# A change to a kernel

A Trainium2 kernel in Tile. Each change is traced through the code before it is run; then its result is given, and at the end why.

## The inputs

From the reference program:

~~~python
kernel_name = 'mk_adaln_d1_jaxref_r4_69b49a'
~~~

The reference program's inputs, by name, type and shape:

~~~text
L0_attn_out: float32 [4, 2048, 256]
L0_attn_Ww: float32 [256, 256]
L0_attn_Wr: float32 [256, 256]
L0_attn_decay: float32 [4]
L0_attn_log_alpha: float32 [4]
L0_ffn_w1_w: float32 [1024, 256]
L0_ffn_w1_s: float32 [1024]
L0_ffn_w2_w: float32 [1024, 256]
L0_ffn_w2_s: float32 [1024]
L0_ffn_h1_w: float32 [1024, 1024]
L0_ffn_h1_s: float32 [1024]
L0_ffn_h2_w: float32 [1024, 1024]
L0_ffn_h2_s: float32 [1024]
L0_ffn_w3_w: float32 [256, 1024]
L0_ffn_w3_s: float32 [256]
L0_c: float32 [4, 256]
L0_wmod: float32 [256, 1536]
~~~

## The kernel

This version passes the check below. Parts that the changes do not touch are left out, as marked.

~~~python
from contextlib import ExitStack, contextmanager
import numpy as np
import concourse.bass as bass
import concourse.tile as tile
from concourse import mybir
from concourse._compat import with_exitstack
F32 = mybir.dt.float32
FR = mybir.dt.float32r
BF = mybir.dt.bfloat16
U16 = mybir.dt.uint16
I32 = mybir.dt.int32
AF = mybir.ActivationFunctionType
ALU = mybir.AluOpType
AX = mybir.AxisListType
PSUM = bass.MemoryType.PSUM
DRAM = bass.MemoryType.DRAM
P = 128
C = 64
K = 32
IDENT = 0
KEPT = 128
DIFF, STRICT, PROW, TAIL = (KEPT + n for n in (0, 64, 128, 192))
NCONST = KEPT + 193
# ... lines 24 to 34 left out
def over(ap, dim, n):
    shape = list(ap.shape)
    shape.insert(dim, n)
    return ap.unsqueeze(dim).to_broadcast(shape)
class Engine:
    def __init__(self, eng):
        self.eng, self.last = eng, None
    def __getattr__(self, name):
        make = getattr(self.eng, name)
        def call(*args, **kwargs):
            made = make(*args, **kwargs)
            self.last = made.ins
            return made
        return call
@with_exitstack
def adaln_block_kernel(ctx: ExitStack, tc: tile.TileContext, x_in, ww, wr, decay, log_alpha, w1, w2, h1, h2, w3, scol,
                       s3, c_t, wmod, consts, out):
    nc = tc.nc
    B, T, D = x_in.shape
    H = decay.shape[0]
    HID = w1.shape[1]
    NK, NH = D // P, HID // P
    NS = T // C
    NP = NS // 2
    N = 2 * B * C
    EPS = 1e-5
# ... lines 61 to 63 left out
    def stage():
        with ExitStack() as stack:
            for e in engines:
                if e.last is not None:
                    stack.enter_context(tc.issue_after(e.last))
            yield
    cp = ctx.enter_context(tc.tile_pool(name="const", bufs=1))
    ps2 = ctx.enter_context(tc.tile_pool(name="ps2", bufs=2, space=PSUM))
    ps1 = ctx.enter_context(tc.tile_pool(name="ps1", bufs=1, space=PSUM))
    pf = ctx.enter_context(tc.tile_pool(name="pf", bufs=3, space=PSUM))
    dp = ctx.enter_context(tc.tile_pool(name="dram", bufs=1, space=DRAM))
    kept = cp.tile([P, KEPT], F32, name="kept")
    ident = kept[:, IDENT:IDENT + P]
    wwT = cp.tile([P, NK, D], F32, name="wwT")
    wrT = cp.tile([P, 2, NK, D], F32, name="wrT")
    sc = cp.tile([P, 4, NH], F32, name="sc")
    LT = cp.tile([P, 4, C], F32, name="LT")
    NLT = cp.tile([P, 4, C], F32, name="NLT")
    gpT = cp.tile([P, 2, C], F32, name="gpT")
    gtail = cp.tile([P, H], F32, name="gtail")
    gC = cp.tile([P, 2], F32, name="gC")
    mod = cp.tile([P, 6, 2, D], F32, name="mod")
    half = cp.tile([P, 8], F32, name="half")
    SA, CA, GA, SB, CB, GB = range(6)
    fw1 = cp.tile([P, NK, HID], FR, name="fw1")
    fw2 = cp.tile([P, NK, HID], FR, name="fw2")
    fw3 = cp.tile([P, NH, D], FR, name="fw3")
    flag = cp.tile([1, 1], I32, name="flag")
    ys = [cp.tile([P, 2, D], F32, name=f"y{n}") for n in range(6)]
    rks = [cp.tile([P, 2, D], F32, name=f"rk{n}") for n in range(2)]
    keys = [cp.tile([P, 2, 2, 2, C + 1], F32, name=f"keys{n}") for n in range(2)]
    vs = [cp.tile([P, 2, D], F32, name=f"v{n}") for n in range(2)]
    rkgs = [cp.tile([P, 2, 2, 2, C], F32, name=f"rkg{n}") for n in range(2)]
    xn0 = rkgs[0].rearrange("q p n b t -> q (p n b t)").rearrange("q (n d) -> q n d", n=2)
    wkgs = [cp.tile([P, 2, D], F32, name=f"wkg{n}") for n in range(2)]
    hid = cp.tile([P, 2, D], F32, name="hid")
    IT = cp.tile([P, 2, 8, C], F32, name="IT")
    E = cp.tile([P, 2, 8, C], F32, name="E")
    S = cp.tile([P, 2, 4, C], F32, name="S")
    U = cp.tile([P, K, K], F32, name="U")
    Z = cp.tile([P, 16, K], F32, name="Z")
    Dm = cp.tile([P, 2, 8, K], F32, name="Dm")
    firsts = xn0, Dm.rearrange("q s u i -> q (s u i)").rearrange("q (n d) -> q n d", n=2)
    d1 = dp.tile([4, 2, 8, K, K], F32, name="d1")
    d2 = dp.tile([K, 4, 2, 8, K], F32, name="d2")
    fhs = [dp.tile([NH, P, NH, P], F32, name=f"fh{n}") for n in range(2)]
# ... lines 110 to 113 left out
    ap = ctx.enter_context(tc.tile_pool(name="att", bufs=1))
    st = ctx.enter_context(tc.tile_pool(name="stats", bufs=2))
    def move(out, in_):
        sp.dma_start(out=out, in_=in_)
    def heads(t):
        return t.rearrange("q n (a d) -> q (n a) d", d=C)
    def load(s):
        for b in range(2):
            move(out=ys[s % 6][C * b:C * b + C], in_=x_in[b::2, s * C:(s + 1) * C, :].rearrange("q t d -> t q d"))
    def moments(s, tag="bs"):
        x = ys[s % 6]
        mv = st.tile([P, 2, 2], F32, tag="mv" + tag, name="mv", bufs=2)
        for n in range(2):
            bs = st.tile([P, 6], F32, tag="bs", name="bs")
            dve.bn_stats(bs, x[:, n, :])
            dve.bn_aggr(mv[:, n, :], bs)
        rs = st.tile([P, 2], F32, tag="rs" + tag, name="rs", bufs=2)
        dve.tensor_scalar(rs, mv[:, :, 1], EPS, None, ALU.add)
        pool.tensor_tensor(rs, rs, half[:, 0:2], ALU.pow)
        return mv, rs
    def modulated(to, s, got, shift, scale):
        x, (mv, rs) = ys[s % 6], got
        for n in range(2):
            dve.scalar_tensor_tensor(to[:, n, :], x[:, n, :], mv[:, n, 0:1], mod[:, scale, n, :], ALU.subtract, ALU.mult)
        for n in range(2):
            dve.scalar_tensor_tensor(to[:, n, :], to[:, n, :], rs[:, n:n + 1], mod[:, shift, n, :], ALU.mult, ALU.add)
    def local_hidden(s, hid, got):
        modulated(hid, s, got, SA, CA)
    def local_squares(hid):
        sq = ap.tile([P, 2, D], F32, tag="xn", name="sq")
        act.activation(sq, hid, AF.Square)
        return sq
    def local_sizes(sq):
        rn = st.tile([P, 8], F32, tag="rn", name="rn")
        dve.tensor_reduce(rn, heads(sq), AX.X, ALU.add)
        dve.tensor_scalar(rn, rn, 1e-24, None, ALU.max)
        pool.tensor_tensor(rn, rn, half, ALU.pow)
        return rn
    def local_units(s, hid, rn):
        pool.tensor_tensor(heads(rks[s % 2]), heads(hid), over(rn, 2, C), ALU.mult)
    def local_residual(s, hid):
        x = ys[s % 6]
        t = ap.tile([P, 2, D], F32, tag="tmp", name="gh")
        pool.tensor_tensor(t, hid, mod[:, GA], ALU.mult)
        pool.tensor_tensor(x, x, t, ALU.add)
    def local_keys(s, hid):
        key, rk = keys[s % 2], rks[s % 2]
        tp = ps2.tile([P, 2, 2, 2, P], F32, tag="a2", name="tp")
        for a, src in enumerate((hid, rk)):
            for p in range(2):
                for n in range(2):
                    pe.transpose(tp[:, a, p, n, :], src[:, n, p * P:(p + 1) * P], ident)
        k4, old = (t.rearrange("q p n b t -> q (p n b) t") for t in (key, keys[1 - s % 2]))
        if s > 0:
            act.copy(k4[:, :, 0:1], old[:, :, C:C + 1])
        act.copy(k4[:, :, 1:C + 1], tp[:, 1].rearrange("q p n (b t) -> q (p n b) t", t=C))
        hT = ap.tile([P, 2, 2, P], F32, tag="hT", name="hT")
        act.copy(hT[:, :, 0, :], tp[:, 0, :, 0, :])
        act.copy(hT[:, :, 1, :].rearrange("q p (b t) -> q p b t", t=C)[:, :, ::-1, :],
                 tp[:, 0, :, 1, :].rearrange("q p (b t) -> q p b t", t=C))
        return hT
    def local_reads(s):
        pool.tensor_tensor(rkgs[s % 2].rearrange("q p n b t -> q p (n b) t"),
                           keys[s % 2].rearrange("q p n b t -> q p (n b) t")[:, :, :, 1:C + 1], over(gpT, 2, 4), ALU.mult)
    def local_shift(s):
        rk, wkg = rks[s % 2], wkgs[s % 2]
        for b in range(2):
            if s > 0:
                move(out=wkg[C * b:C * b + 1], in_=rks[1 - s % 2][C * b + C - 1:C * b + C])
            move(out=wkg[C * b + 1:C * b + C], in_=rk[C * b:C * b + C - 1])
    def local_writes(s):
        w4 = wkgs[s % 2].rearrange("q n (a d) -> q n a d", d=C)
        pool.tensor_tensor(w4, w4, over(over(gtail, 1, 2), 3, C), ALU.mult)
    def local_values(s, hT):
        vp = ps1.tile([P, 2, D], F32, tag="a1", name="vp")
        for n in range(2):
            for k in range(NK):
                pe.matmul(vp[:, n, :], lhsT=hT[:, k, n, :], rhs=wwT[:, k, :], start=k == 0, stop=k == NK - 1)
        act.copy(vs[s % 2], vp)
    def local_grams(s, now=True):
        i, key = s % 2, keys[s % 2]
        G = ps2.tile([P, 2, 2, 256], F32, tag="a2", name="G")
        for p in range(2):
            for n in range(2):
                for h in range(2):
                    r = slice(C * h, C * h + C)
                    for b in range(2):
                        pe.matmul(G[C * b:C * b + C, h, p, n * (C + 1):(n + 1) * (C + 1)],
                                  lhsT=key[r, p, n, b, 0:C], rhs=key[r, p, n, b, :], start=True, stop=True)
        g4 = G.rearrange("q h p m -> q (h p) m")[:, :, 0:2 * (C + 1)].rearrange("q a (n t) -> q a n t", t=C + 1)
        def mask(m):
            to, at_, by = ((E, 0, NLT), (IT, 1, LT))[m]
            dve.tensor_tensor(to[:, i].rearrange("q (a n) t -> q a n t", n=2), g4[:, :, :, at_:at_ + C], over(by, 2, 2),
                              ALU.mult)
        if now:
            mask(0)
            mask(1)
        return mask
    def local_begin():
        for b in range(2):
            for k in range(2):
                r = slice(C * b + K * k, C * b + K * k + K)
                move(out=d1[2 * b + k].rearrange("s u j i -> j (s u) i"),
                     in_=E.rearrange("q s u i -> q (s u) i")[r, :, K * k:K * k + K])
        for g in range(2):
            move(out=U[C * g:C * g + C], in_=d1.rearrange("x s u j i -> (x s u) j i"))
        pool.memset(Z, 0.0)
        diag = Z.rearrange("q c i -> q (c i)")
        for g in range(2):
            pool.memset(diag[C * g:C * g + C, g::K + 2], 1.0)
    def local_inverse(j):
        n, w = j // 2 + 1, K - 1 - j
        t = ap.tile([P, 16, K], F32, tag="zt", name="zt")
        dve.tensor_tensor(t[:, 0:n, 0:w], Z[:, 0:n, j:j + 1].to_broadcast([P, n, w]), over(U[:, j, j + 1:K], 1, n),
                          ALU.mult)
        dve.tensor_tensor(Z[:, 0:n, j + 1:K], Z[:, 0:n, j + 1:K], t[:, 0:n, 0:w], ALU.add)
# ... lines 230 to 240 left out
    def local_diagonal():
        E4, D4 = (t.rearrange("q s (a n) i -> q (s a) n i", n=2) for t in (E, Dm))
        dve.transpose(D4[:, :, 0, :], E4[:, :, 0, 0:K])
        for b in range(2):
            dve.transpose(D4[C * b:C * b + K, :, 1, :], E4[C * (1 - b):C * (1 - b) + K, :, 1, 0:K])
    def local_merge1():
        yp = ps2.tile([P, 2, 512], F32, tag="a2", name="yp")
        for i in range(2):
            for u in range(8):
                for b in range(2):
                    a, e, n, m = C * b, C * (b ^ u % 2), u % 2, (4 * i + u // 2) * K
                    pe.matmul(yp[e + K:e + C, n, m:m + K], lhsT=E[a:a + K, i, u, K:C], rhs=Dm[a:a + K, i, u, :],
                              start=True, stop=True)
        Y = ap.tile([P, 2, 8, K], F32, tag="zt", name="Y")
        for b in range(2):
            r = slice(C * b + K, C * b + C)
            act.copy(Y.rearrange("q s (a n) i -> q n (s a) i", n=2)[r],
                     yp[r, :, 0:8 * K].rearrange("q n (a i) -> q n a i", i=K))
        return Y
    def local_merge2(Y):
        ep = ps1.tile([P, 2, 8, K], F32, tag="a1", name="ep")
        for i in range(2):
            for u in range(8):
                for b in range(2):
                    a = C * b
                    pe.matmul(ep[a:a + K, i, u, :], lhsT=Y[a + K:a + C, i, u, :], rhs=E[a + K:a + C, i, u, K:C],
                              start=True, stop=True)
        for b in range(2):
            r = slice(C * b, C * b + K)
            act.copy(E[r, :, :, K:C], ep[r])
    UNITS = [(p, n, h, b) for p in range(2) for n in range(2) for h in range(2) for b in range(2)]
    BY_NH = [(p, n, h, b) for p in range(2) for b in range(2) for n in range(2) for h in range(2)]
    BY_NB = [(p, n, h, b) for p in range(2) for h in range(2) for n in range(2) for b in (1, 0)]
    def at(p, h):
        return slice(P * p + C * h, P * p + C * h + C)
    def rec_state(s):
        key, rkg, v = keys[s % 2], rkgs[s % 2], vs[s % 2]
        R = ps2.tile([P, 2, 512], F32, tag="a2", name="R")
        O = ps2.tile([P, 2, 512], F32, tag="a2", name="O")
        for p, n, h, b in UNITS:
            r, m = slice(C * h, C * h + C), (2 * n + p) * C
            e = C * (b ^ n)
            pe.matmul(R[e:e + C, h, m:m + C], lhsT=key[r, p, n, b, 0:C], rhs=S[r, b, 2 * p + n, :], start=True, stop=True)
        for p, n, h, b in BY_NH:
            r, o, m = slice(C * h, C * h + C), C * (h ^ n), (2 * p + b) * C
            pe.matmul(O[o:o + C, n, m:m + C], lhsT=S[r, b, 2 * p + n, :], rhs=rkg[r, p, n, b, :], start=True, stop=True)
        by = "q n (p h e) -> q h (n p) e"
        dve.tensor_tensor(v.rearrange(by, p=2, h=2), v.rearrange(by, p=2, h=2),
                          R[:, :, 0:256].rearrange("q h (m e) -> q h m e", e=C), ALU.subtract)
        oT = ap.tile([P, 4, 2, C], F32, tag="oT", name="oT", bufs=2)
        act.copy(oT.rearrange("q (p n) b t -> q n p (b t)", n=2), O[:, :, 0:256].rearrange("q n (p c) -> q n p c", p=2))
        return oT
    def rec_values(s):
        v = vs[s % 2]
        V = ps2.tile([P, 2, 512], F32, tag="a2", name="V")
        for p, n, h, b in BY_NB:
            q, e, u = slice(C * b, C * b + C), C * (b ^ n), 4 * h + 2 * p + n
            pe.matmul(V[q, n, at(p, h)], lhsT=E[e:e + C, s % 2, u, :], rhs=v[e:e + C, n, at(p, h)], start=True, stop=True)
        vn = ap.tile([P, 2, D], F32, tag="vn", name="vn")
        act.copy(vn, V[:, :, 0:D])
        return vn
    def rec_update(s, vn, oT):
        wkg = wkgs[s % 2]
        new = ps2.tile([P, 2, 2, 256], F32, tag="a2", name="new")
        OI, SS = new[:, :, 0, :], new[:, :, 1, :]
        for p, n, h, b in UNITS:
            q, m = slice(C * b, C * b + C), (2 * p + n) * C
            pe.matmul(SS[C * h:C * h + C, b, m:m + C], lhsT=wkg[q, n, at(p, h)], rhs=vn[q, n, at(p, h)],
                      start=True, stop=True)
        for p, n, h, b in UNITS:
            q, o, u, m = slice(C * b, C * b + C), C * (h ^ n), 4 * h + 2 * p + n, (2 * p + n) * C
            pe.matmul(OI[o:o + C, b, m:m + C], lhsT=vn[q, n, at(p, h)], rhs=IT[q, s % 2, u, :], start=True, stop=True)
        for p in range(2):
            m = slice(2 * p, 2 * p + 2)
            dve.scalar_tensor_tensor(S[:, :, m, :].rearrange("q b m e -> q b (m e)"),
                                     S[:, :, m, :].rearrange("q b m e -> q b (m e)"), gC[:, p:p + 1],
                                     SS[:, :, p * P:(p + 1) * P], ALU.mult, ALU.add)
        new4 = OI.rearrange("q b (m t) -> q m b t", t=C)
        if oT is None:
            oT = ap.tile([P, 4, 2, C], F32, tag="oT", name="oT", bufs=2)
            dve.tensor_copy(oT, new4)
        else:
            dve.tensor_tensor(oT, new4, oT, ALU.add)
        return oT
    def rec_out(s, oT):
        ap_ = ps1.tile([P, 2, D], F32, tag="a1", name="ap_")
        for n in range(2):
            for p in range(2):
                pe.matmul(ap_[:, n, :], lhsT=oT[:, 2 * p + n].rearrange("q b t -> q (b t)"), rhs=wrT[:, n, p, :],
                          start=p == 0, stop=p == 1)
        return ap_
    def rec_gain(s, ap_, eng=pool):
        y = ys[s % 6]
        t = ap.tile([P, 2, D], F32, tag="ga", name="ga")
        dve.tensor_tensor(t, ap_, mod[:, GA], ALU.mult)
        eng.tensor_tensor(y, y, t, ALU.add)
    def split(to, a, eng=None):
        act.copy(to[0], a)
        (eng or dve).tensor_tensor(to[1], a, to[0].bitcast(F32), ALU.subtract)
    def ffn_norm(s, got, xn=None):
        xn = ap.tile([P, 2, D], F32, tag="xn", name="xn") if xn is None else xn
        modulated(xn, s, got, SB, CB)
        return xn
    def ffn_turn(s, xn, hs, exact):
        tp = ps1.tile([P, NK, 2, P], F32, tag="a1", name="tpf")
# ... lines 346 to 354 left out
    class Ffn:
        GATED, GELU, LAST = 16, 64, 8
        UNITS = GATED + GELU + LAST
        def __init__(self, g, hs, fp, exact):
            self.g, self.a, self.fp, self.exact = g, hs, fp, exact
            self.parts = 2 if exact else 1
            self.next, self.new, self.coming, self.todo, self.lower, self.at = None, [], [], None, [], 0
        def run(self):
            for n, _ in enumerate(self.fractions()):
                while self.lower and self.lower[0][0] <= n:
                    self.lower.pop(0)[1]()
                self.at = n + 1
                yield
        def fractions(self):
            for o in range(NH):
                yield from self.gated(o)
            for layer in range(2):
                for o in range(NH):
                    yield from self.hidden(layer, o)
            yield from self.last()
# ... lines 375 to 382 left out
        def boundary(self, n):
            left = -(n + 1 - self.GATED) % 32
            return 0.92 * left if n >= self.GATED - 4 and 0 < left < 4 else None
        def ring(self, k):
            return self.fp.tile([P, k, P], FR if self.exact else F32, tag="w", name="w", bufs=3)
        def fetch(self, src, o):
            t = self.ring(src.shape[0] // P)
            nc.sync.dma_start(out=t, in_=src[:, o:o + P].rearrange("(k p) o -> p k o", p=P))
            return t
        def acts(self, o):
            if o == 0:
                self.next = self.fp.tile([P, NH, self.parts, N], FR if self.exact else F32, tag="act", name="act")
            to = self.next[:, o, 0, :]
            if self.exact:
                to = self.fp.tile([P, N], F32, tag="raw", name="raw", bufs=4)
            return to
        def done(self, o, to, eng=dve, wait=0):
            if self.exact:
                high, low = (self.next[:, o, n, :] for n in range(2))
                act.copy(high, to)
                self.lower.append((self.at + wait, lambda: eng.tensor_tensor(low, to, high.bitcast(F32), ALU.subtract)))
            if o == NH - 1:
                self.a = self.next
        def product(self, ps, w, units):
            count = w.shape[1] * self.parts
            for m in range(count):
                k, i = divmod(m, self.parts)
                pe.matmul(ps, lhsT=w[:, k, :], rhs=self.a[:, k, i, :], start=m == 0, stop=m == count - 1)
                if (m + 1) * units % count == 0 and m < count - 1:
                    yield
        def gated(self, o):
            pair = []
            for w, src in ((fw1, w1), (fw2, w2)):
                ps = pf.tile([P, N], F32, tag="f", name="ps1")
# ... lines 417 to 427 left out
            if o == NH - 1:
                self.done(o, to, wait=2)
            if o > NH - 4:
                self.stream(o - NH + 3)
            yield
        def stream(self, m):
            if self.exact and m < 2 * NH:
                w = self.ring(NH)
                self.coming.append(w)
                act.dma_start(out=w.bitcast(F32), in_=fhs[m // NH][m % NH])
        def hidden(self, layer, o):
            ps = pf.tile([P, N], F32, tag="f", name="ps2")
            w = self.coming.pop(0) if self.exact else self.fetch((h1, h2)[layer], o * P)
            yield from self.product(ps, w, 4)
            to = self.acts(o)
            act.activation(to, ps, AF.Gelu, scale=sc[:, 2 + layer, o:o + 1])
            self.done(o, to, wait=2)
            self.stream(layer * NH + o + 3)
            yield
        def last(self):
            ps = [pf.tile([P, 2, D], F32, tag="f", name="ps3") for i in range(2)]
            most, count = (NH - 1) * self.parts, NH * self.parts
            def some(i, n, ms):
                at_ = slice((2 * i + n) * P, (2 * i + n + 1) * P)
                for d in (0,) if self.exact else range(0, D, P):
                    w = fw3 if self.exact else self.fetch(w3, d)
                    for m in ms if self.exact else range(count):
                        k, j = divmod(m, self.parts)
                        pe.matmul(ps[i][:, n, d:d + w.shape[2]], lhsT=self.a[:, k, j, at_], rhs=w[:, k, :],
                                  start=m == 0, stop=m == count - 1)
            for i in range(2):
                if self.exact:
                    some(i, 0, range(most))
                yield
                yield
            for i in range(2):
                some(i, 0, range(most, count))
                some(i, 1, range(count))
                t = ap.tile([P, 2, D], F32, tag="gb", name="gb")
                dve.tensor_tensor(t, ps[i], mod[:, GB], ALU.mult)
                self.new.append((2 * self.g + i, t))
                if self.g == NP - 1:
                    self.store(dve)
                yield
                yield
        def store(self, eng):
            s, t = self.new.pop(0)
            y = ys[s % 6]
            eng.tensor_tensor(y, y, t, ALU.add)
            for b in range(2):
                rows = out[b::2, s * C:(s + 1) * C, :].rearrange("q t d -> t q d")
                move(out=rows, in_=y[C * b:C * b + C])
    with tc.tile_pool(name="setup", bufs=1) as su:
        wmv = wmod.rearrange("(k p) o -> p k o", p=P)
        wm = [su.tile([P, NK, 2 * D], F32, name=f"wm{n}") for n in range(3)]
        act.dma_start(out=wm[0], in_=wmv[:, :, 0:2 * D])
        cT = su.tile([P, NK, B], F32, name="cT")
        move(out=cT, in_=c_t.rearrange("(k p) b -> p k b", p=P))
        dec = su.tile([P, 2, H], F32, name="dec")
        move(out=dec[:, 0, :], in_=decay.partition_broadcast(P))
        load(0)
        load(1)
        sk = su.tile([P, NCONST - KEPT], F32, name="sk")
        move(out=sk, in_=consts[:, KEPT:NCONST])
        move(out=kept, in_=consts[:, 0:KEPT])
        move(out=dec[:, 1, :], in_=log_alpha.partition_broadcast(P))
        move(out=wm[1], in_=wmv[:, :, 2 * D:4 * D])
        load(2)
        move(out=wwT, in_=ww.rearrange("(k p) o -> p k o", p=P))
        parts = [(t, w, k) for t, w in ((fw1, w1), (fw2, w2)) for k in range(NK)]
        parts += [(fw3, w3, k) for k in range(0, NH, 4)] + [(fhs[n], w, k) for n, w in enumerate((h1, h2)) for k in range(NH)]
        staged, seen, gone = [], [], []
        def fetch(count):
            for n in range(count):
                t = su.tile([P, HID], F32, tag="st", name="st", bufs=10)
                _, w, k = parts[len(staged)]
                staged.append(t)
                k2 = HID // w.shape[1]
                act.dma_start(out=t.rearrange("q (k o) -> q k o", k=k2),
                              in_=w[P * k:P * (k + k2), :].rearrange("(k p) o -> p k o", p=P))
        bad = pf.tile([1, 512], F32, tag="f", name="bad")
        ones = su.tile([P, 1], BF, name="ones")
        dve.memset(ones, 1.0)
        def look(count):
            for n in range(len(seen), len(seen) + count):
                seen.append(n)
                with stage():
                    low = su.tile([P, HID], BF, tag="low", name="low", bufs=2)
                    act.copy(low, staged[n].bitcast(U16).rearrange("q (o e) -> q o e", e=2)[:, :, 0])
                    for m in range(2):
                        pe.matmul(bad, lhsT=ones, rhs=low[:, 512 * m:512 * m + 512], start=n == 0 and m == 0,
                                  stop=n == len(parts) - 1 and m == 1)
        def keep(count):
            for n in range(count):
                at_ = 6 + len(gone)
                to, w, k = parts[at_]
                gone.append(at_)
                with stage():
                    act.dma_start(out=to[:, :, k, :].rearrange("o p c -> p o c"),
                                  in_=staged[at_].rearrange("q (o c) -> q o c", c=P))
        def bulk(count, more=1):
            for n in range(count):
                look(1)
                keep(1)
                with stage():
                    fetch(min(more, len(parts) - len(staged)))
        def part(at_, n):
            return sk[:, at_ - KEPT:at_ - KEPT + n]
        sg = su.tile([P, NK * B + H], F32, name="sg")
        gam = sg[:, NK * B:]
        act.activation(sg[:, 0:NK * B], cT.rearrange("q k b -> q (k b)"), AF.Sigmoid)
        act.activation(gam, dec[:, 0, :], AF.Sigmoid)
        scT = su.tile([P, NK, B], F32, name="scT")
        dve.tensor_tensor(scT.rearrange("q k b -> q (k b)"), cT.rearrange("q k b -> q (k b)"), sg[:, 0:NK * B], ALU.mult)
        scb = su.tile([P, NK, B, C], F32, name="scb")
        dve.tensor_copy(scb, over(scT, 3, C))
        with stage():
            fetch(8)
        lg = su.tile([P, H], F32, name="lg")
        with stage():
            act.activation(lg, gam, AF.Ln)
        def rows(n, k):
            return scb[:, k, 2 * n:2 * n + 2, :].rearrange("q b t -> q (b t)")
        def modulation(j):
            got = []
            for n in range(2):
                ps = pf.tile([P, 2, D], F32, tag="f", name="ps_mod")
                for k in range(NK):
                    pe.matmul(ps, lhsT=rows(n, k), rhs=wm[j][:, k, :], start=k == 0, stop=k == NK - 1)
                got.append(ps)
            return got
        with stage():
            got = [moments(0), moments(1)]
            for n, ps in enumerate(modulation(0)):
                dve.tensor_copy(mod[:, SA, n, :], ps[:, 0, :])
                dve.tensor_scalar(mod[:, CA, n, :], ps[:, 1, :], 1.0, None, ALU.add)
            lgc = su.tile([P, 2], F32, name="lgc")
# ... lines 565 to 575 left out
        hids = [su.tile([P, 2, D], F32, name=f"hid{n}") for n in range(3)] + [hid]
        def begin(s, got):
            local_hidden(s, hids[s], got)
            sq = ap.tile([P, 2, D], F32, tag="xn", name="sq")
            dve.tensor_tensor(sq, hids[s], hids[s], ALU.mult)
            return local_sizes(sq)
        with stage():
            rn = begin(0, got[0])
            local_units(0, hids[0], rn)
        with stage():
            rn = begin(1, got[1])
            local_units(1, hids[1], rn)
            dve.tensor_tensor(LT, LT, over(part(STRICT, C), 1, 4), ALU.mult)
            dve.tensor_scalar(NLT, LT, -1.0, None, ALU.mult)
        with stage():
            hT0 = local_keys(0, hids[0])
        with stage():
            local_values(0, hT0)
        with stage():
            hT1 = local_keys(1, hids[1])
            masks = [local_grams(0, False), local_grams(1, False)]
        with stage():
            masks[0](0)
            masks[1](0)
        with stage():
            local_begin()
            local_shift(0)
            local_shift(1)
            masks[0](1)
            masks[1](1)
            got = moments(2)
        with stage():
            local_values(1, hT1)
        look(8)
        with stage():
            rn = begin(2, got)
        with stage():
            for n in range(6):
                to, w, k = parts[n]
                k2 = HID // w.shape[1]
                dve.tensor_copy(to[:, k:k + k2, :].rearrange("q k o -> q (k o)"), staged[n])
            local_units(2, hids[2], rn)
        with stage():
            first = su.tile([K, K], F32, name="first")
            act.copy(first, U[P - K:P, 0, :])
            fetch(4)
            move(out=wm[2], in_=wmv[:, :, 4 * D:6 * D])
            load(3)
            move(out=wrT[:, 0], in_=wr.rearrange("(k p) o -> p k o", p=P))
            for h in range(2):
                move(out=wrT[C * (1 - h):C * (1 - h) + C, 1], in_=wr.rearrange("(k h p) o -> h p k o", h=2, p=C)[h])
            s3b = su.tile([P, D], F32, name="s3b")
            move(out=s3b, in_=s3.partition_broadcast(P))
            move(out=sc, in_=scol)
        for j in range(K - 1):
            with stage():
                local_inverse(j)
        alc = su.tile([P, 2, 2], F32, name="alc")
# ... lines 634 to 637 left out
                    act.copy(alc[r, n, :], dec[r, 1, :].rearrange("q (p h) -> q h p", h=2)[:, h ^ n, :])
            act.activation(alc, alc, AF.Exp)
        with stage():
            for n, ps in enumerate(modulation(1)):
                act.copy(mod[:, GA, n, :], ps[:, 0, :])
                act.copy(mod[:, SB, n, :], ps[:, 1, :])
        keep(2)
        with stage():
            hT = local_keys(2, hids[2])
        with stage():
            for n, ps in enumerate(modulation(2)):
                act.activation(mod[:, CB, n, :], ps[:, 0, :], AF.Identity, bias=1.0)
                act.copy(mod[:, GB, n, :], ps[:, 1, :])
        bulk(4, 0)
        def bounded(to):
            ab = su.tile([P, D], F32, tag="size", name="size", bufs=2)
            dve.scalar_tensor_tensor(ab, to, -1.0, to, ALU.mult, ALU.max)
            dve.tensor_scalar(ab, ab, 0.25, None, ALU.max)
            dve.tensor_scalar(to, to, 0.0, 2.0, ALU.is_ge, ALU.mult)
            dve.scalar_tensor_tensor(to, to, -1.0, ab, ALU.add, ALU.mult)
# ... lines 658 to 660 left out
        with stage():
            for n in range(2):
                bounded(mod[:, GA, n, :])
            local_writes(0)
            local_writes(1)
            local_reads(1)
        with stage():
            for n in range(2):
                bounded(mod[:, GB, n, :])
            dve.tensor_tensor(mod[:, GB], mod[:, GB], over(s3b, 1, 2), ALU.mult)
            local_residual(0, hids[0])
        with stage():
            got = moments(3)
            for p in range(2):
                for n in range(2):
                    dve.tensor_scalar(wrT[:, n, p, :], wrT[:, n, p, :], alc[:, n, p:p + 1], None, ALU.mult)
        with stage():
            local_diagonal()
            act.copy(first[:, 0:1], Dm[0:K, 1, 7, K - 1:K])
            fetch(6)
        with stage():
            Y = local_merge1()
        with stage():
            local_merge2(Y)
        bulk(1)
        with stage():
            vn = rec_values(0)
            rn = begin(3, got)
            local_residual(1, hids[1])
        bulk(1)
        with stage():
            oT = rec_update(0, vn, None)
            local_shift(2)
            local_units(3, hid, rn)
        with stage():
            oT1 = rec_state(1)
        bulk(1)
        with stage():
            vn = rec_values(1)
        with stage():
            a = rec_out(0, oT)
        with stage():
            rec_gain(0, a, dve)
        with stage():
            oT = rec_update(1, vn, oT1)
        bulk(1)
        with stage():
            got = moments(0)
            local_values(2, hT)
        with stage():
            hT = local_keys(3, hid)
        with stage():
            a = rec_out(1, oT)
        with stage():
            local_grams(2)
            local_shift(3)
        bulk(1)
        with stage():
            rec_gain(1, a, dve)
        with stage():
            ffn_norm(0, got, firsts[0])
        bulk(len(parts) - len(seen))
        with stage():
            got = moments(1)
            local_grams(3)
        with stage():
            ffn_norm(1, got, firsts[1])
            local_begin()
            local_residual(2, hids[2])
        with stage():
            local_values(3, hT)
            local_reads(3)
            local_writes(2)
            local_writes(3)
            local_residual(3, hid)
        some = su.tile([1, 1], F32, name="some")
        dve.tensor_reduce(some, bad, AX.X, ALU.add)
        dve.tensor_scalar(flag, some, 0.0, None, ALU.is_gt)
    val = nc.values_load(flag, min_val=0, max_val=1)
    COSTS = {"state": (1.05, 0.75, 0.6, (("a2", 2.6), ("a2", 2.6))), "merge1": (0.5, 0, 1.2, (("a2", 2.4),)),
             "merge2": (0.6, 0, 1.2, (("a1", 2.4),)), "V": (0.5, 0, 0.6, (("a2", 1.8),)),
             "update": (1.05, 1.7, 0, (("a2", 3.2),)), "out": (1.55, 0, 0, (("a1", 9.0),)), "gain": (0, 0.75, 0, ()),
             "fmom": (0, 1.3, 0, ()), "norm": (0, 2.0, 0, ()), "turn": (0.45, 0.75, 0.6, (("a1", 2.6),)),
             "mom": (0, 1.3, 0, ()), "hidden": (0, 2.0, 0, ()), "squares": (0, 0, 0.65, ()), "sizes": (0, 0.9, 0, ()),
             "keys": (0.85, 0, 1.7, (("a2", 2.9),)), "values": (1.55, 0, 0.6, (("a1", 2.5),)),
             "gram": (0.6, 1.4, 0, (("a2", 2.7),)), "row": (0, 0.55, 0, ()), "diag": (0, 1.3, 0, ())}
    class Beside:
        RANK = ("diag", "merge1", "merge2", "V", "update", "state1", "gram", "begin", "blocks", "keys", "gain", "out", "fmom",
                "norm", "turn", "units1", "row", "state0", "units0", "sizes", "squares", "shift", "reads", "values",
                "writes", "residual", "hidden", "mom", "load")
        SHARED = {"squares": "sizes", "norm": "turn"}
        APART = ("row", "mom", "hidden", "sizes")
        def __init__(self, exact, fp, done):
            self.exact, self.fp, self.hs, self.had = exact, fp, None, {}
            self.t, self.dve, self.act, self.limit, self.gated, self.taken, self.ahead = 0.0, 0.0, 0.0, None, False, False, False
            self.free = {"a1": [0.0], "a2": [0.0, 0.0]}
            self.done = dict.fromkeys(done, -20.0) | {("begin", 1): -4.0}
            self.todo = []
            for g in range(NP):
                self.pair(g)
            self.todo.sort(key=lambda e: self.RANK.index(f"{e[0][0]}{e[0][1] % 2}" if e[0][0] in ("state", "units") else e[0][0]))
        def add(self, kind, s, what, args, after, to=None):
            if (kind, s) not in self.done:
                self.todo.append(((kind, s), what, args, after, to))
        def step(self, s):
            oT = f"oT{s % 2}"
            self.add("state", s, rec_state, (s,), [("update", s - 1, 2.8), ("out", s - 2, 0), ("reads", s, 2.5)], oT)
            self.add("V", s, rec_values, (s,), [("merge2", s // 2, 4.2), ("state", s, 3.6), ("values", s, 3.5)], "vn")
            self.add("update", s, rec_update, (s, "vn", oT), [("V", s, 2.2), ("writes", s, 2.0)], oT)
            self.add("out", s, rec_out, (s, oT), [("update", s, 4.0), ("gain", s - 1, 0)], "ap")
            self.add("gain", s, rec_gain, (s, "ap"), [("out", s, 1.9), ("residual", s, 3.5)])
            self.add("fmom", s, lambda s: moments(s, "f"), (s,), [("gain", s, 3.0), ("norm", s - 2, 0)], f"fmv{s % 2}")
            self.add("norm", s, ffn_norm, (s, f"fmv{s % 2}"), [("fmom", s, 2.8), ("turn", s - 1, 0)], "xn")
            self.add("turn", s, self.turn, (s, "xn"), [("norm", s, 2.6)] + ([("gated", s // 2 - 1, 0)] if s > 1 else []))
        def local(self, s):
            g = s // 2
            self.add("load", s, load, (s,), [("store", s - 6, 0)] if s > 5 else [])
            self.add("mom", s, moments, (s,), [("load", s, 6.0), ("hidden", s - 1, 0)], "mv")
            self.add("hidden", s, local_hidden, (s, hid, "mv"),
                     [("mom", s, 2.8), ("keys", s - 1, 0), ("residual", s - 1, 1.5)])
            self.add("squares", s, local_squares, (hid,), [("hidden", s, 2.4), ("sizes", s - 1, 0)], "sq")
            self.add("sizes", s, local_sizes, ("sq",), [("squares", s, 1.2)], "rn")
            self.add("units", s, local_units, (s, hid, "rn"), [("sizes", s, 1.5), ("shift", s - 1, 0), ("keys", s - 2, 0)])
            self.add("residual", s, local_residual, (s, hid), [("units", s, 0)])
            self.add("keys", s, local_keys, (s, hid), [("units", s, 4.0), ("values", s - 1, 0), ("gram", s - 2, 0),
                                                       ("state", s - 2, 0), ("reads", s - 2, 0)], "hT")
            self.add("reads", s, local_reads, (s,), [("keys", s, 2.0), ("state", s - 2, 0)])
            self.add("values", s, local_values, (s, "hT"), [("keys", s, 2.4), ("V", s - 2, 0)])
            self.add("shift", s, local_shift, (s,), [("units", s, 3.0), ("update", s - 2, 0)])
            self.add("writes", s, local_writes, (s,), [("shift", s, 4.5)])
            self.add("gram", s, local_grams, (s,), [("keys", s, 2.8), ("V", g * 2 - 1, 0), ("update", g * 2 - 1, 0)])
        def pair(self, g):
            a, b = 2 * g, 2 * g + 1
            if g > 0:
                self.add("diag", g, local_diagonal, (), [("blocks", g, 10.0)])
                self.add("merge1", g, local_merge1, (), [("diag", g, 2.2)], "Y")
                self.add("merge2", g, local_merge2, ("Y",), [("merge1", g, 3.2)])
            self.step(a)
            self.step(b)
            self.local(a)
            self.local(b)
            if g > 0:
                self.add("begin", g, local_begin, (), [("gram", a, 0), ("gram", b, 0)])
                for j in range(K - 1):
                    self.add("row", (g, j), local_inverse, (j,), [("row", (g, j - 1), 0) if j else ("begin", g, 11.0)])
                self.add("blocks", g, local_blocks, (), [("row", (g, K - 2), 1.0)])
        def turn(self, s, xn):
            if s % 2 == 0:
                self.hs = self.fp.tile([P, NK, 2 if self.exact else 1, N], FR if self.exact else F32, tag="hs",
                                       name="hs", bufs=1)
            ffn_turn(s, xn, self.hs, self.exact)
        def ready(self, key, after):
            if key[0] in self.SHARED and self.taken:
                return None
            if any((k, s) not in self.done for k, s, _ in after):
# ... lines 816 to 820 left out
            for on, busy in ((on_dve, self.dve), (on_act, self.act)):
                if on:
                    t = max(t, busy - on_pe - 0.7)
                    if self.limit is not None and max(self.t + on_pe, busy) + on > self.limit:
                        t = max(t, self.limit)
            tiles = [k for k, _ in tiles]
            for k in set(tiles):
                t = max(t, sorted(self.free[k])[tiles.count(k) - 1])
            return t
        def hinders(self, n, soon):
            key = self.todo[n][0]
            kept = self.t, self.dve, self.act, {k: list(v) for k, v in self.free.items()}
            self.takes(key)
            self.t = kept[0]
            late = any(m < n and kept[0] < r < kept[0] + 4 and self.todo[m][0][0] not in self.APART
                       and (self.ready(self.todo[m][0], self.todo[m][3]) or 0) > r + 0.1 for r, m in soon)
            self.t, self.dve, self.act, self.free = kept
            return late
        def takes(self, key):
# ... lines 840 to 842 left out
            for k, time in tiles:
                self.free[k].sort()
                self.free[k][0] = max(start + time, self.dve + 0.3 if on_dve else 0, self.act + 0.3 if on_act else 0)
            if key[0] == "gain":
                self.free["a1"] = [self.dve + 0.3]
        def issue(self, e):
            key, what, args, _, to = e
            self.todo.remove(e)
            with stage():
                got = what(*(self.had[a] if isinstance(a, str) else a for a in args))
            if to:
                self.had[to] = got
            if key[0] in self.SHARED:
                self.taken = True
            if key[0] in self.SHARED.values():
                self.taken = False
            self.done[key] = self.t
            self.takes(key)
        def run(self, until=None):
            while True:
                soon = [(r, n) for n, e in enumerate(self.todo) if (r := self.ready(e[0], e[3])) is not None]
                now = next((n for r, n in soon if r <= self.t and not self.hinders(n, soon)), None)
                if now is not None:
                    self.issue(self.todo[now])
                elif until and until not in self.done:
                    self.t = max(self.t + 0.2, min(soon)[0])
                else:
                    return
        def passed(self, on_pe, on_dve, on_act):
            self.t += on_pe
            if on_dve:
                self.dve = max(self.dve, self.t) + on_dve
            if on_act:
                self.act = max(self.act, self.t) + on_act
    SET_UP = [(kind, s) for s in range(4) for kind in (
        "load", "mom", "hidden", "squares", "sizes", "units", "residual", "keys", "values", "shift", "writes", "gram")]
    SET_UP += [(kind, s) for s in range(2) for kind in ("state", "V", "update", "out", "gain", "fmom", "norm", "turn")]
    SET_UP += [("reads", s) for s in (0, 1, 3)] + [("merge2", 0), ("begin", 1)]
    def steps(exact):
        for e in engines:
            e.last = None
        with tc.tile_pool(name="ffn", bufs=2) as fp:
            beside = Beside(exact, fp, SET_UP)
            for s in range(2):
                with stage():
                    beside.turn(s, firsts[s])
            f = None
            for g in range(NP):
                beside.run(("turn", 2 * g + 1))
                beside.t = max(beside.t, beside.done["turn", 2 * g + 1] + 2.2)
                before, f = f, Ffn(g, beside.hs, fp, exact)
                run, n = f.run(), 0
                while True:
                    with stage():
                        if next(run, run) is run:
                            break
                    beside.passed(*f.cost(n))
                    left, beside.gated = f.boundary(n), n < Ffn.GATED - 1
                    beside.ahead = g > 1
                    beside.limit = None if left is None else beside.t + left
                    if before and n == Ffn.GATED + 1:
                        with stage():
                            before.store(pool)
                        beside.done["store", 2 * g - 1] = beside.t
                    if g < NP - 1 and n == Ffn.UNITS - 3:
                        with stage():
                            f.store(pool)
                        beside.done["store", 2 * g] = beside.t
                    if n == Ffn.GATED - 1:
                        beside.done["gated", g] = beside.t
                    beside.run()
                    n += 1
            assert not beside.todo, beside.todo
    with tc.If(val == 0) as cmp:
        steps(True)
    with cmp.Else():
        steps(False)
def kernel(**inputs):
    import concourse.bacc as _bacc
    from concourse.bass_utils import run_bass_kernel_spmd as _run
    g = {k: np.asarray(v) for k, v in inputs.items()}
    scales = np.stack([g[f"L0_ffn_{k}_s"].reshape(-1, P) for k in ("w1", "w2", "h1", "h2")])
    given = {
        "x": g["L0_attn_out"], "ww": g["L0_attn_Ww"].T, "wr": g["L0_attn_Wr"].T, "decay": g["L0_attn_decay"],
        "log_alpha": g["L0_attn_log_alpha"], "w1": g["L0_ffn_w1_w"].T, "w2": g["L0_ffn_w2_w"].T,
        "h1": g["L0_ffn_h1_w"].T, "h2": g["L0_ffn_h2_w"].T, "w3": g["L0_ffn_w3_w"].T,
        "scol": scales.transpose(2, 0, 1), "s3": g["L0_ffn_w3_s"], "c_t": g["L0_c"].T, "wmod": g["L0_wmod"],
        "consts": constants(),
    }
    nc = _bacc.Bacc("TRN2", target_bir_lowering=False, num_devices=1)
    arrays, args = {}, []
    for name, a in given.items():
        a = np.ascontiguousarray(a)
        arrays[f"in_{name}_dram"] = a
        args.append(nc.dram_tensor(f"in_{name}_dram", a.shape, mybir.dt.from_np(a.dtype), kind="ExternalInput").ap())
    shape = g["L0_attn_out"].shape
    args.append(nc.dram_tensor("out_0_dram", shape, F32, kind="ExternalOutput").ap())
# ... lines 940 to 944 left out
~~~

## The check

Each version is built for the chip and then run in the instruction-level simulator with its race detector on. The run must end, and the outputs must be finite and agree with the reference within bounds. A version can fail by a data race, a semaphore race, a deadlock, NaN or inf, wrong values, a read of memory that it has not written, or a refusal by the build. The simulator fills memory that was never written with NaN and refuses most reads of bytes that still belong to an earlier tile. Tile gives a tile its slot at its first write; tiles of one tag take their slots in the order in which the code first writes them, while other ready work may be reordered; a deadlock over slots is found when the kernel is built.

## Change 1, to the kernel above

~~~diff
--- before.py
+++ after.py
@@ -491,15 +491,14 @@
         move(out=sk, in_=consts[:, KEPT:NCONST])
         move(out=kept, in_=consts[:, 0:KEPT])
         move(out=dec[:, 1, :], in_=log_alpha.partition_broadcast(P))
-        move(out=wm[1], in_=wmv[:, :, 2 * D:4 * D])
         load(2)
         move(out=wwT, in_=ww.rearrange("(k p) o -> p k o", p=P))
         parts = [(t, w, k) for t, w in ((fw1, w1), (fw2, w2)) for k in range(NK)]
         parts += [(fw3, w3, k) for k in range(0, NH, 4)] + [(fhs[n], w, k) for n, w in enumerate((h1, h2)) for k in range(NH)]
-        staged, seen, gone = [], [], []
+        staged, seen, known, gone = [], [], [], []
         def fetch(count):
             for n in range(count):
-                t = su.tile([P, HID], F32, tag="st", name="st", bufs=10)
+                t = su.tile([P, HID], F32, tag="st", name="st", bufs=14)
                 _, w, k = parts[len(staged)]
                 staged.append(t)
                 k2 = HID // w.shape[1]
@@ -510,12 +509,19 @@
         dve.memset(ones, 1.0)
         def look(count):
             for n in range(len(seen), len(seen) + count):
-                seen.append(n)
                 with stage():
-                    low = su.tile([P, HID], BF, tag="low", name="low", bufs=2)
+                    low = su.tile([P, HID], BF, tag="low", name="low", bufs=3)
                     act.copy(low, staged[n].bitcast(U16).rearrange("q (o e) -> q o e", e=2)[:, :, 0])
+                seen.append(low)
+                if len(seen) - len(known) == 3:
+                    counted()
+        def counted():
+            while len(known) < len(seen):
+                n = len(known)
+                known.append(n)
+                with stage():
                     for m in range(2):
-                        pe.matmul(bad, lhsT=ones, rhs=low[:, 512 * m:512 * m + 512], start=n == 0 and m == 0,
+                        pe.matmul(bad, lhsT=ones, rhs=seen[n][:, 512 * m:512 * m + 512], start=n == 0 and m == 0,
                                   stop=n == len(parts) - 1 and m == 1)
         def keep(count):
             for n in range(count):
@@ -525,12 +531,6 @@
                 with stage():
                     act.dma_start(out=to[:, :, k, :].rearrange("o p c -> p o c"),
                                   in_=staged[at_].rearrange("q (o c) -> q o c", c=P))
-        def bulk(count, more=1):
-            for n in range(count):
-                look(1)
-                keep(1)
-                with stage():
-                    fetch(min(more, len(parts) - len(staged)))
         def part(at_, n):
             return sk[:, at_ - KEPT:at_ - KEPT + n]
         sg = su.tile([P, NK * B + H], F32, name="sg")
@@ -542,7 +542,7 @@
         scb = su.tile([P, NK, B, C], F32, name="scb")
         dve.tensor_copy(scb, over(scT, 3, C))
         with stage():
-            fetch(8)
+            fetch(12)
         lg = su.tile([P, H], F32, name="lg")
         with stage():
             act.activation(lg, gam, AF.Ln)
@@ -587,6 +587,7 @@
             local_units(1, hids[1], rn)
             dve.tensor_tensor(LT, LT, over(part(STRICT, C), 1, 4), ALU.mult)
             dve.tensor_scalar(NLT, LT, -1.0, None, ALU.mult)
+        look(2)
         with stage():
             hT0 = local_keys(0, hids[0])
         with stage():
@@ -606,7 +607,8 @@
             got = moments(2)
         with stage():
             local_values(1, hT1)
-        look(8)
+        look(10)
+        counted()
         with stage():
             rn = begin(2, got)
         with stage():
@@ -619,6 +621,7 @@
             first = su.tile([K, K], F32, name="first")
             act.copy(first, U[P - K:P, 0, :])
             fetch(4)
+            move(out=wm[1], in_=wmv[:, :, 2 * D:4 * D])
             move(out=wm[2], in_=wmv[:, :, 4 * D:6 * D])
             load(3)
             move(out=wrT[:, 0], in_=wr.rearrange("(k p) o -> p k o", p=P))
@@ -641,14 +644,15 @@
             for n, ps in enumerate(modulation(1)):
                 act.copy(mod[:, GA, n, :], ps[:, 0, :])
                 act.copy(mod[:, SB, n, :], ps[:, 1, :])
-        keep(2)
+        keep(6)
         with stage():
             hT = local_keys(2, hids[2])
         with stage():
             for n, ps in enumerate(modulation(2)):
                 act.activation(mod[:, CB, n, :], ps[:, 0, :], AF.Identity, bias=1.0)
                 act.copy(mod[:, GB, n, :], ps[:, 1, :])
-        bulk(4, 0)
+        look(4)
+        counted()
         def bounded(to):
             ab = su.tile([P, D], F32, tag="size", name="size", bufs=2)
             dve.scalar_tensor_tensor(ab, to, -1.0, to, ALU.mult, ALU.max)
@@ -678,64 +682,66 @@
             local_diagonal()
             act.copy(first[:, 0:1], Dm[0:K, 1, 7, K - 1:K])
             fetch(6)
+        keep(2)
         with stage():
             Y = local_merge1()
+            local_residual(1, hids[1])
         with stage():
             local_merge2(Y)
-        bulk(1)
         with stage():
             vn = rec_values(0)
             rn = begin(3, got)
-            local_residual(1, hids[1])
-        bulk(1)
         with stage():
             oT = rec_update(0, vn, None)
             local_shift(2)
             local_units(3, hid, rn)
+            local_residual(2, hids[2])
+        look(2)
         with stage():
             oT1 = rec_state(1)
-        bulk(1)
         with stage():
             vn = rec_values(1)
         with stage():
             a = rec_out(0, oT)
+        look(1)
         with stage():
             rec_gain(0, a, dve)
         with stage():
             oT = rec_update(1, vn, oT1)
-        bulk(1)
         with stage():
             got = moments(0)
+            a = rec_out(1, oT)
+            local_shift(3)
+        look(1)
+        with stage():
             local_values(2, hT)
         with stage():
             hT = local_keys(3, hid)
         with stage():
-            a = rec_out(1, oT)
-        with stage():
-            local_grams(2)
-            local_shift(3)
-        bulk(1)
+            masks = [local_grams(2, False), local_grams(3, False)]
+            ffn_norm(0, got, firsts[0])
         with stage():
             rec_gain(1, a, dve)
-        with stage():
-            ffn_norm(0, got, firsts[0])
-        bulk(len(parts) - len(seen))
+        look(2)
+        counted()
+        some = su.tile([1, 1], F32, name="some")
         with stage():
             got = moments(1)
-            local_grams(3)
+        with stage():
+            for m in range(2):
+                masks[0](m)
         with stage():
             ffn_norm(1, got, firsts[1])
+        with stage():
+            dve.tensor_reduce(some, bad, AX.X, ALU.add)
+            dve.tensor_scalar(flag, some, 0.0, None, ALU.is_gt)
+        with stage():
+            for m in range(2):
+                masks[1](m)
             local_begin()
-            local_residual(2, hids[2])
-        with stage():
             local_values(3, hT)
-            local_reads(3)
-            local_writes(2)
-            local_writes(3)
-            local_residual(3, hid)
-        some = su.tile([1, 1], F32, name="some")
-        dve.tensor_reduce(some, bad, AX.X, ALU.add)
-        dve.tensor_scalar(flag, some, 0.0, None, ALU.is_gt)
+            for k in range(NH):
+                move(out=fhs[1][:, :, k, :], in_=h2[k * P:(k + 1) * P, :].rearrange("p (o c) -> o p c", c=P))
     val = nc.values_load(flag, min_val=0, max_val=1)
     COSTS = {"state": (1.05, 0.75, 0.6, (("a2", 2.6), ("a2", 2.6))), "merge1": (0.5, 0, 1.2, (("a2", 2.4),)),
              "merge2": (0.6, 0, 1.2, (("a1", 2.4),)), "V": (0.5, 0, 0.6, (("a2", 1.8),)),
@@ -754,7 +760,7 @@
             self.exact, self.fp, self.hs, self.had = exact, fp, None, {}
             self.t, self.dve, self.act, self.limit, self.gated, self.taken, self.ahead = 0.0, 0.0, 0.0, None, False, False, False
             self.free = {"a1": [0.0], "a2": [0.0, 0.0]}
-            self.done = dict.fromkeys(done, -20.0) | {("begin", 1): -4.0}
+            self.done = dict.fromkeys(done, -20.0) | {("begin", 1): -2.0}
             self.todo = []
             for g in range(NP):
                 self.pair(g)
@@ -875,9 +881,11 @@
             if on_act:
                 self.act = max(self.act, self.t) + on_act
     SET_UP = [(kind, s) for s in range(4) for kind in (
-        "load", "mom", "hidden", "squares", "sizes", "units", "residual", "keys", "values", "shift", "writes", "gram")]
-    SET_UP += [(kind, s) for s in range(2) for kind in ("state", "V", "update", "out", "gain", "fmom", "norm", "turn")]
-    SET_UP += [("reads", s) for s in (0, 1, 3)] + [("merge2", 0), ("begin", 1)]
+        "load", "mom", "hidden", "squares", "sizes", "units", "keys", "values", "shift", "gram")]
+    SET_UP += [("residual", s) for s in range(3)]
+    SET_UP += [(kind, s) for s in range(2) for kind in ("reads", "writes", "state", "V", "update", "out", "gain", "fmom",
+                                                        "norm", "turn")]
+    SET_UP += [("merge2", 0), ("begin", 1)]
     def steps(exact):
         for e in engines:
             e.last = None
~~~

### Trace

1. Hunks in order.
 - The wm[1] load moves later; `st` goes from 10 to 14 slots.
 - `look` writes `low` (2 to 3 slots) and appends the tile to `seen`; the new `counted` does the matmuls into `bad`.
 - `bulk` is removed; fetch(8) becomes fetch(12).
 - look(2), look(10), keep(6), look(4), keep(2) and single looks replace the old calls.
 - The tail moves residual(1), residual(2), rec_out(1) (tag a1), shift(3) and the masks of grams 2 and 3 (tag a2).
 - Reads 3, writes 2 and 3 and residual 3 leave the setup; fhs[1] is filled by eight DRAM moves from h2.
 - SET_UP drops the matching entries, and one planning time becomes -2.0.

2. Sizes. Heads and `rn` give D=256 and NK=2. `range(0, NH, 4)` with k2 = HID//D gives HID=1024 and NH=8. `parts` is then 4 + 2 + 16 = 22: entries 6..13 are fhs[0], 14..21 are fhs[1]. B=4, N=512.

3. Counts. Fetches are 12+4+6 = 22. Looks are 2+10+4+2+1+1+2 = 22, so `stop=n == len(parts) - 1` is reached at n=21, m=1. Keeps are 6+2 = 8, so at_ runs 6..13, which is exactly fhs[0], k=0..7. The last counts agree with the list.

4. Are `st` slots reused before their readers are traced? Tiles 0..13 take 14 slots. fetch(4) makes 12..15; tiles 14 and 15 replace 0 and 1, whose readers (look, then `dve.tensor_copy(to[...], staged[n])` for n=0..5) stand earlier. fetch(6) makes 16..21 over tiles 2..7; 2..5 are likewise read, and 6 and 7 are read by keep(6) earlier. keep(2) reads 12 and 13, which are not replaced. Every release precedes its taker.

5. Can `low` deadlock with deferred matmuls? Three slots. look(2) leaves 0 and 1 pending; n=2 makes three and `counted()` drains them. Next come 3-5, 6-8 and 9-11. look(4): 12-14 drain, 15 by the explicit call. Then 16 and 17 pend over the slots of 13 and 14; 18 takes the slot of 15, already counted, and triggers a drain. Tiles 19, 20 and 21 drain together. A fourth pending tile never occurs.

6. `bad` is in tag f with 3 slots. Its first write is the matmul at n=2 of look(10), after modulation(0) as before, so the order in the tag stays. It keeps one slot until `dve.tensor_reduce(some, bad, ...)`; modulation(1) and (2) need two each, released by their copies. `start` occurs only at n=0, so no later start clears the bank's bits; the Trainium skill's PSUM page says a start clears the whole bank's bits in its quadrants, and no other tile shares that bank.

7. Space. Setup grows by 4×4096 + 2048 = 18432 bytes. Printed setup tiles: wm 12288, st 57344, low 6144, hids 6144, scb 2048, size 2048, s3b 1024, sk 772, and small ones: about 88 KB. The ffn pool that opens after setup closes holds act 2×32768, w 3×4096, raw 4×2048, hs 8192 = 94208 in the exact branch, over the same const, att and stats pools. The setup stays under a peak that already builds. Seven lines of the setup's tile code are unseen elsewhere, so only the printed sum is claimed.

8. Tag a1 has one slot. The stage with `a = rec_out(1, oT)` writes ap_; `local_values(2, hT)` writes vp before `rec_gain(1, a, dve)` in the code. Does vp waiting for ap_ close a cycle? vp's matmul waits for the DVE read `dve.tensor_tensor(t, ap_, mod[:, GA], ALU.mult)`. That read's ordering edge goes to the last DVE instruction, in ffn_norm(0). `stage()` orders only like engines, so the edge carries no PE or ACT work.

9. What does ffn_norm(0) need? moments(0) (DVE and one Pool power), mod SB and CB, and firsts[0], which is rkgs[0]; local_reads(1) wrote rkgs[1], so no pending reader holds it. The Pool predecessors are units 3 and residual 2, neither behind vp. Tag ga was freed by rec_gain(0). PE transposes of keys(3), grams 2 and 3 and the ACT copies do queue behind vp, but the gain does not read them. The chain is gain, then vp, then the rest: a delay, without a cycle.

10. Tag a2: grams(2) and grams(3) hold both slots until masks[0] and masks[1]. After them the setup writes no further a2 tile; values(3) uses a1. masks[0] is after `ffn_norm`, masks[1] after the flag, all DVE; the reduction waits for counted matmuls, which need no a2 slot. No cycle.

11. Data order. E is masked for both halves before `local_begin()`, and after rec_values(1); IT after rec_update(1). Dm, overwritten by ffn_norm(1) as firsts[1], was last read by merge1. shift(2) still precedes units(3), so row C-1 of rks[1] is the old one; shift(3) follows rec_update(1), which read wkgs[1]. moments(1) follows rec_gain(1). Residuals 1 and 2 follow `bounded(mod[:, GA...])` and precede gain 1; hids[1] and hids[2] have their own tiles.

12. Deferred work. residual(3) waits only for units 3, done; hidden(4) lists `("residual", s - 1, 1.5)`, so hid still holds block 3. reads(3) needs keys 3 and state 1, done; state 3 lists reads 3. update 2 and 3 list writes 2 and 3. All four operations therefore occur once and before their consumers. `ready` and `takes` are partly left out; these kinds already occur there for later s.

13. wm[1] is written by the later `move` and first read in modulation(1), after it. For fhs[1], `fhs[1][:, :, k, :]` is [8,128,128] in (o,p,c) and h2's view is the same shape; k=0..7 fills every slab. The raw fp32 bytes equal what keep stored. The move is on SP and the reader is on ACT, but d1 and fhs are Tile tiles, so Tile makes the semaphore wait; the Trainium skill's DMA page rests such an order on the completion semaphore, not the queue. `k` at that level is captured by no later closure.

14. Weighing. Counts, slots, consumers and first writers all close. The riskiest access is vp taking the only a1 slot before the gain's read is traced; it closes because `rec_gain(1, a, dve)` hangs on no PE or ACT work behind vp. The forecast is that the version passes, with remaining doubt in the slot order and the unseen scheduling lines.

Verdict before the run: it passes the check (chance of passing: 80 in 100).

### Result

The version passed the check.

## Why change 1 passed

A near version produced NaN or inf:

~~~text
NonfiniteError: fh1_110 has 131072 nan elements, 100%
~~~

From that version to this one:

~~~diff
--- before.py
+++ after.py
@@ -741,4 +741,6 @@
             local_begin()
             local_values(3, hT)
+            for k in range(NH):
+                move(out=fhs[1][:, :, k, :], in_=h2[k * P:(k + 1) * P, :].rearrange("p (o c) -> o p c", c=P))
     val = nc.values_load(flag, min_val=0, max_val=1)
     COSTS = {"state": (1.05, 0.75, 0.6, (("a2", 2.6), ("a2", 2.6))), "merge1": (0.5, 0, 1.2, (("a2", 2.4),)),
~~~

The place most easily broken was who writes `fhs[1]`. In the kernel before, `keep(2)`, `bulk(4, 0)`, five `bulk(1)` calls and the last `bulk` of 5 made 2+4+5+5 = 16 stores, filling `fhs[0]` and `fhs[1]`. Change 1 removes `bulk` and leaves `keep(6)` and `keep(2)`: 8 stores, parts 6 to 13, all `fhs[0]`. The only remaining writer of `fhs[1]` is the loop `move(out=fhs[1][:, :, k, :], in_=h2[k * P:(k + 1) * P, :]...)`, eight trips that cover every `k` with the same fp32 data.

The near version lacks exactly that loop. Its message names `fh1_110` with 131072 NaN elements, 100%. The tile holds 8·128·8·128 = 1048576 elements, and one slab holds 128·8·128 = 131072, which is what `act.dma_start(out=w.bitcast(F32), in_=fhs[m // NH][m % NH])` reads for m of 8 or more. That read is the likely one, since the message prints no instruction.

The deciding rule is the check's: memory never written is NaN. In the passing version the DRAM tile's dependency orders the moves before the reads; by the DMA skill page a completion semaphore, not a shared queue, gives such an order.

On a chip. No chip run of this version is shown, and a pass in the simulator leaves that open.

The trace in hindsight. Steps 3 and 13 decided it: 8 keeps end at part 13, and the eight moves then fill `fhs[1]`, shapes matching at [8,128,128]. Step 7 is false in "Seven lines of the setup's tile code are unseen": the left-out setup ranges 565 to 575, 634 to 637 and 658 to 660 are 11+4+3 = 18 lines. Step 14 called the a1 slot the riskiest access; the near run shows that the `fhs[1]` fill was the exposed one. The pass settles the doubts over slot order, the a1 wait and space in the build. Step 12 leans on `ready` and `takes`, partly left out, and step 7's space comparison on a partial sum.

To carry over. When a change drops calls that stored parts of a list into a DRAM scratch tile, recount the stores that remain and find, for each tile still read later, the line that writes every slab of it.
